# A change to a kernel

A Trainium2 kernel in raw Bass. Each change is traced through the code before it is run; then its result is given, and at the end why.

## The inputs

The reference program's inputs, by name, type and shape:

~~~text
x: float32 [16, 100, 512]
ctx_2048: float32 [16, 361, 512]
mask_BxS2_bk0: bool [16, 361]
g_xattn: float32 [1]
g_ffn: float32 [1]
L0_xattn_norm_w: float32 [512]
L0_xattn_wq: float32 [512, 512]
L0_xattn_wk: float32 [512, 512]
L0_xattn_wv: float32 [512, 512]
L0_xattn_wo: float32 [512, 512]
L0_xattn_wg: float32 [512, 512]
L0_ffn_gate_up_packed: int32 [2816, 64]
L0_ffn_gate_up_scales: float16 [4, 2816]
L0_ffn_down_packed: int32 [512, 176]
L0_ffn_down_scales: float16 [11, 512]
~~~

## The kernel

This version passes the check below. Parts that the changes do not touch are left out, as marked.

~~~python
from contextlib import ExitStack
import numpy as np
import concourse.bass as bass
from concourse import mybir
F32, F32R, BF16, F16 = mybir.dt.float32, mybir.dt.float32r, mybir.dt.bfloat16, mybir.dt.float16
I32, I16, U8 = mybir.dt.int32, mybir.dt.int16, mybir.dt.uint8
ALU = mybir.AluOpType
ACT = mybir.ActivationFunctionType
AXIS_X = mybir.AxisListType.X
B, L, D = 16, 100, 512
M = 361
HEADS, HD = 16, 32
KT = D // 128
NB = 4
# ... lines 15 to 17 left out
HPG = HEADS // HG
TAIL = 96
# ... lines 20 to 24 left out
VW = HD + 2
HALF = D // 2
# ... lines 27 to 30 left out
TG = 320
# ... lines 32 to 40 left out
UP_PIECES, DOWN_PIECES = KINDS.count("u") * (GROUPS - 1), KINDS.count("d") * (GROUPS - 1)
LEFT = [sum(1 if k == "u" else 2 for k in KINDS[:q]) for q in range(len(KINDS) + 1)]
LN_EPS, RMS_EPS = 1e-5, 1e-6
def build(nc, x, ctx_tail, ctx_full, mask, mask_tail, g_xattn, g_ffn, norm_w, wq, wk, wv, wo, wg,
          packed, gu_scales, dn_scales, identity, shifts, x1_dram, gu_dram, dn_dram, out):
    es = ExitStack()
    with es:
        def sem(name):
            return es.enter_context(nc.semaphore(name))
# ... lines 50 to 55 left out
        normw = sb(es, "normw", [128, KT], F32)
# ... lines 57 to 67 left out
        W, raw = {}, {}
        def weight(name):
            hi = sb(phase_a, f"{name}_hi", [128, KT, D], F32R)
            with ExitStack() as arrival:
                raw[name] = sb(arrival, f"{name}_raw", [128, KT, D], F32)
            W[name] = [hi, sb(phase_a, f"{name}_lo", [128, KT, D], F32R)]
# ... lines 74 to 79 stand in the diff
        scale_a = sb(phase_a, "scale_a", [128, 2 * D], F16)
        left = [sb(phase_a, f"left{s}", [128, 2 * D], F32R) for s in range(2)]
        weight("wq")
        weight("wk")
        ctxT = [sb(phase_a, f"ctxT_{half}", [128, KT, KC], F32R) for half in ("hi", "lo")]
        weight("wg")
# ... lines 86 to 99 left out
        weight("wo")
        xa = sb(phase_a, "xa", [L, 2, D], F32)
# ... lines 102 to 104 left out
        gate = [sb(phase_a, f"gate{b}", [L, D], F32) for b in range(NB)]
# ... lines 106 to 110 left out
        def down_tiles(tiles):
            for c in tiles:
                wdn[c] = [sb(phase_b, f"wdn{c}_{half}", [128, D], F32R) for half in ("hi", "lo")]
# ... lines 114 to 119 left out
        mn = [sb(phase_b, f"mn{m}", [128, D], F32) for m in range(3)]
        xb = sb(phase_b, "xb", [128, 3, D], F32)
        xr = [sb(phase_b, "xr0", [128, D], F32)]
# ... lines 123 to 125 left out
        yo = [sb(phase_b, "yo0", [128, D], F32)]
# ... lines 127 to 133 left out
        xr.append(sb(phase_b, "xr1", [128, D], F32))
# ... lines 135 to 144 left out
        yo.append(sb(phase_b, "yo1", [128, D], F32))
# ... lines 146 to 148 left out
        FLAGS = bank[7]
        s_ident = sem("identity_loaded")
        s_shift, s_scales = sem("shifts_loaded"), sem("gate_up_scales_loaded")
        s_mask = sem("mask_loaded")
# ... lines 153 to 158 stand in the diff
        s_whole = {name: sem(f"{name}_hi_done") for name in s_w}
        s_split = {name: sem(f"{name}_split") for name in s_w}
        s_setup = sem("dve_setup")
        s_tanh = sem("gates_tanh")
# ... lines 163 to 202 left out
        HI, LO = 0, 1
# ... lines 204 to 226 left out
        def ring(first, count):
            return slice(first % RING, first % RING + count)
# ... lines 229 to 239 left out
        PASSES = ((HI, HI), (HI, LO), (LO, HI))
# ... lines 241 to 247 left out
        def product_lo_last(out_ap, lhs, rhs, tiles, wait_hi, wait_lo):
            wait_hi()
            for t in range(tiles):
                for p, a in enumerate((HI, LO)):
                    nc.tensor.matmul(out_ap, lhs(a, t), rhs(HI, t), start=t == 0 and p == 0, stop=False)
            last = None
            for t in range(tiles):
                wait_lo(t)
                last = nc.tensor.matmul(out_ap, lhs(HI, t), rhs(LO, t), start=False, stop=t == tiles - 1)
            return last
        HEAD = ["X0", "X1", "X2", "X3", "Q0", "K0"]
        BESIDE = {0: ["Q1", "B0"], 1: ["K1", "T3", "B1"], 2: ["O0"], 3: ["O1", "B2"], 4: ["Q2", "O2"], 5: ["O3", "K2", "T0"],
                  6: ["G0"], 7: ["Q3", "G1"], 8: ["K3", "X0"], 9: ["T1", "G2", "X1"], 10: ["G3", "X2"], 11: ["X3", "K0"],
                  12: ["Q0"], 13: ["T2", "A0"], 14: ["A1"], 15: ["A2"]}
        LOOP_FROM, AHEAD, SCORES_AT = 6, 2, 2
# ... lines 263 to 269 left out
        SPLIT_JOBS = [n for n in CYCLE if n[0] in "XQKABT"]
# ... lines 271 to 278 left out
        SPLIT_OF_LAST = sum(n[0] == "T" for n in OF_LAST)
        def order(c):
            return {0: FIRST_CYCLE, GROUPS: LAST_CYCLE}.get(c, CYCLE) if isinstance(c, int) else CYCLE
        BANK_OF = dict(G0=0, Q3=2, G1=1, K3=0, X0=3, T1=2, G2=1, X1=0, G3=1, X2=0, X3=2, K0=1, Q0=0, T2=2, A0=1, A1=0, A2=2,
# ... lines 283 to 286 left out
        def users(c):
            if not isinstance(c, int) or 0 < c < GROUPS:
# ... lines 289 to 292 left out
        def bank_of(c, name):
            return ({0: BANK_OF_FIRST, GROUPS - 1: BANK_OF_THIRD, GROUPS: BANK_OF_LAST}.get(c, BANK_OF) if isinstance(c, int) else BANK_OF)[name]
        def job_bank(c, name):
            return bank[bank_of(c, name)]
        def split_count(c, name):
            if isinstance(c, int) and c in (0, GROUPS):
                before = len(SPLIT_JOBS) * c - SPLIT_OF_LAST if c else 0
                return before + [n for n in order(c) if n in SPLIT_JOBS].index(name) + 1
# ... lines 301 to 303 left out
        def exists(c, name):
            return not isinstance(c, int) or (1 <= c if name in OF_LAST else 0 <= c < GROUPS)
        def before_in_bank(c, name, number):
            while True:
# ... lines 308 to 312 left out
                if isinstance(c, int) and c < 0:
# ... lines 314 to 317 left out
        def step_ahead(g, i):
            g, i = (g, i + AHEAD) if i + AHEAD < STEPS else (g + 1, i + AHEAD - STEPS)
            return [(g, i)] if not isinstance(g, int) or g < GROUPS else []
        def scores_at(g, i):
# ... lines 322 to 324 left out
            return [(g, hg)] if not isinstance(g, int) or g < GROUPS else []
        def last_step(g, i):
            return (g, i - 1) if i else (g - 1, STEPS - 1)
        def value_cols(name, vh, rows, blk):
            c, half = int(name[1]), "AB".index(name[0])
            cols = slice(HPG * 2 * VW * half, HPG * 2 * VW * (half + 1))
            return vb[vh][rows, c, blk, cols].rearrange("p (h w) -> p h w", w=VW)[:, :, 0:HD]
# ... lines 332 to 334 left out
        FULL_JOBS = [f"V{c}" for c in range(CHUNKS)] + ["X"] + [f"{k}{hg}" for hg in range(HG) for k in "KQT"]
# ... lines 336 to 340 left out
        def _(sp):
# ... lines 342 to 345 left out
                sp.dma_start(xn[:, b, :], x[b]).then_inc(s_x[b], 16)
            sp.dma_start(ident[:, :], identity).then_inc(s_ident, 16)
            sp.dma_start(normw[:, :], norm_w).then_inc(s_normw, 16)
            def load_weight(name, w):
# ... lines 350 to 360 stand in the diff
            sp.dma_start(scale16[:, :], gu_scales).then_inc(s_scales, 16)
            def load_residual(g, b):
                sp.dma_start(xa[:, b % 2, :], x[bass.ds(NB * g + b, 1)].rearrange("o t d -> (o t) d")).then_inc(s_xa[b % 2], 16)
            def load_tokens(g, b):
                sp.wait_ge(s_pj, split_count(g, f"X{b}"))
# ... lines 366 to 383 left out
            def load_piece(g, q):
                sp.dma_start(words[q % 2][:, :], packed[bass.ds(len(KINDS) * g + q, 1), :, :].broadcast_to([4, 32, D]))\
                  .then_inc(s_words[q % 2], 16)
            def load_scales(g, d):
                sp.dma_start(scale[:, :], dn_scales[bass.ds(KINDS.count("d") * g + d, 1), :].broadcast_to([128, 2 * D]))\
                  .then_inc(s_dscale, 16)
            def keep(g, q, r):
                sp.wait_ge(s_left, LEFT[-1] * g + LEFT[q] + r + 1)
                if KINDS[q] == "u":
                    to = gu_dram[bass.ds(KINDS.count("u") * g + KINDS[:q].count("u"), 1), :, :]
                else:
                    to = dn_dram[bass.ds(2 * (KINDS.count("d") * g + KINDS[:q].count("d")) + r, 1), :, :]
                s = (LEFT[q] + r) % 2
                sp.dma_start(to.rearrange("o p c -> (o p) c"), left[s][:, :].bitcast(F32)).then_inc(s_kept[s], 16)
            def behind_decoding(g, q, stage, last):
# ... lines 399 to 403 left out
                if stage == 4 and not (last and "d" not in KINDS[q + 1:]):
                    load_scales(g, KINDS[:q].count("d") + 1)
# ... lines 406 to 412 left out
            def load_down(tiles):
                for c in tiles:
                    for half in range(2):
                        sp.dma_start(wdn[c][half][:, :].bitcast(F32), dn_dram[2 * (c // 2) + half, :, D * (c % 2):D * (c % 2) + D])\
# ... lines 417 to 436 left out
            def cycle(g, last=False):
                for i in range(LOOP_FROM, LOOP_FROM + STEPS):
# ... lines 439 to 442 left out
                    for name in BESIDE[i]:
                        if name[0] == "X" and not last:
# ... lines 445 to 535 left out
        def _(pool):
            nc.gpsimd.memset(halfpow[:, :], -0.5).then_inc(s_pconst, 1)
            nc.gpsimd.memset(ones[:, :], 1.0).then_inc(s_pconst, 1)
            def mask_bias(g):
                wait_apart(pool, s_mraw, 16 * (g + 1))
                if not isinstance(g, int) or g:
                    wait_apart(pool, s_sc, STEPS * g)
                nc.gpsimd.tensor_scalar(mb[:, :], mraw[:, :], 1.0, MASKED, ALU.subtract, ALU.mult).then_inc(s_mb, 1)
            def ctx_lo(g, k):
                pool.wait_ge(s_ctxhi, KT * g + k + 1)
                nc.gpsimd.tensor_tensor(ctxT[LO][:, k, :], ctx_raw[:, k, :], ctxT[HI][:, k, :].bitcast(F32),
                                        ALU.subtract).then_inc(s_ctxlo, 1)
# ... lines 548 to 561 left out
            def weight_lo(name, k):
                pool.wait_ge(s_whole[name], k + 1)
                nc.gpsimd.tensor_tensor(W[name][LO][:, k, :], raw[name][:, k, :], W[name][HI][:, k, :].bitcast(F32), ALU.subtract)\
                  .then_inc(s_split[name], 1)
            nc.gpsimd.memset(vb[HI][:, :, :, :].bitcast(F32), 0.0).then_inc(s_vones, 1)
            nc.gpsimd.memset(vb[LO][:, :, :, :].bitcast(F32), 0.0).then_inc(s_vones, 1)
# ... lines 568 to 570 left out
            for n, (c, first, count, blk) in enumerate((c, *seg) for c in range(CHUNKS) for seg in SEGMENTS[c]):
                wait_apart(pool, s_vones, n + 2)
                nc.gpsimd.memset(vb[HI][first:first + count, c, blk, :].rearrange("p (h w) -> p h w", w=VW)[:, :, HD:HD + 1].bitcast(F32),
                                 1.0).then_inc(s_vones, 1)
            wait_apart(pool, s_vones, VALUES_SET)
            for k in range(KT):
                ctx_lo(0, k)
            mask_bias(0)
# ... lines 579 to 584 stand in the diff
                nc.gpsimd.tensor_tensor(rstd[:, 0:3], var[:, 0:3], halfpow[:, 0:3], ALU.pow).then_inc(s_bpow, 1)
            def hidden_lo(j, t):
                n = FT * j + t
                pool.wait_ge(s_hhi, n + 1)
                cols = ring(TG * j, TG)
                nc.gpsimd.tensor_tensor(hT[t][LO][:, cols], hidden[n % 2][:, :], hT[t][HI][:, cols].bitcast(F32), ALU.subtract)\
# ... lines 591 to 651 left out
        def _(act):
            def weight_hi(name, k):
                if k == 0:
                    act.wait_ge(s_w[name], 16)
                src = raw[name][:, k, :]
                if name in ("wq", "wg"):
                    nc.scalar.activation(W[name][HI][:, k, :], src, ACT.Copy, scale=normw[:, k:k + 1]).then_inc(s_whole[name], 1)
                else:
                    nc.scalar.activation(W[name][HI][:, k, :], src, ACT.Copy).then_inc(s_whole[name], 1)
            def ctx_hi(g, k):
                if k == 0:
                    act.wait_ge(s_ctx, 16 * (g + 1))
                    if not isinstance(g, int) or g:
                        act.wait_ge(s_pj, split_count(g - 1, "K3"))
                nc.scalar.activation(ctxT[HI][:, k, :], ctx_raw[:, k, :], ACT.Copy).then_inc(s_ctxhi, 1)
            def job_hi(c, name):
                n = int(name[1])
                src = job_bank(c, name)
                if name[0] == "G":
                    act.wait_ge(s_g, NB * owner(c, name) + n + 1)
                    if not isinstance(owner(c, name), int) or owner(c, name):
                        act.wait_ge(s_x1st[n], 16 * owner(c, name) + 16)
                    nc.scalar.activation(gate[n][:, :], src[0:L, :], ACT.Tanh, scale=0.5).then_inc(s_gate, 1)
                    return
                act.wait_ge(s_pj, split_count(c, name))
                if name[0] in "AB":
                    for first, count, blk in SEGMENTS[n]:
                        rows = slice(first, first + count)
                        last = nc.scalar.activation(value_cols(name, HI, rows, blk),
                                                    src[rows, 0:HALF].rearrange("p (h d) -> p h d", d=HD), ACT.Copy)
                elif name[0] == "X":
                    last = nc.scalar.activation(xT[HI][:, :, L * n:L * n + L],
                                                src[:, 0:KT * L].rearrange("p (k t) -> p k t", k=KT), ACT.Copy)
                elif name[0] == "Q":
                    last = nc.scalar.activation(qT[HI][:, :], src[:, 0:GT], ACT.Copy, scale=HD ** -0.5)
                elif name[0] == "K":
                    last = nc.scalar.activation(kT[HI][:, :], src[:, 0:KC], ACT.Copy)
                else:
                    last = nc.scalar.activation(oT[HI][:, n, :], src[:, 0:GT], ACT.Copy)
                last.then_inc(s_pjhi, 1)
            def exp_step(g, i):
                n = STEPS * g + i
                act.wait_ge(s_max, n + 1)
                if not isinstance(n, int) or n >= 2:
                    act.wait_ge(s_pt, n - 1)
                for b in range(NB):
                    cols = slice(TAIL * b, TAIL * b + TAIL)
                    last = nc.scalar.activation(probs[i % 2][:, cols], SC[i % HPG][0:L, cols], ACT.Exp, bias=nmax[:, i % 4, b:b + 1])
                last.then_inc(s_exp, 1)
            def probsT_hi(g, i):
                n = STEPS * g + i
                act.wait_ge(s_pt, n + 1)
                if not isinstance(n, int) or n >= 2:
                    act.wait_ge(s_pv, n - 1)
                nc.scalar.activation(pT[i % 2][HI][:, :, :].rearrange("k c t -> k (c t)"), PT[:, 0:CHUNKS * L],
                                     ACT.Copy).then_inc(s_pthi, 1)
            def step(g, i, last=False):
# ... lines 709 to 711 left out
                for job in beside(g, i):
                    if job[1][0] != "O":
                        job_hi(*job)
# ... lines 715 to 726 left out
            act.wait_ge(s_gates, 32)
            nc.scalar.activation(tanhs[:, :], gates[:, :], ACT.Tanh).then_inc(s_tanh, 1)
            act.wait_ge(s_setup, 3)
            act.wait_ge(s_ident, 16)
# ... lines 731 to 750 stand in the diff
                nc.scalar.activation(mT[j % 2][HI][:, :, 128 * m:128 * m + rows],
                                     turned(j, m)[:, 0:KT * rows].rearrange("p (k t) -> p k t", k=KT), ACT.Copy).then_inc(s_mthi, 1)
            def full_hi(b, name):
                act.wait_ge(f_pj, full_count(b, name))
                n = int(name[1:] or 0)
                if name[0] == "V":
                    last = nc.scalar.activation(vb[HI][:, n, 0, :].rearrange("p (h w) -> p h w", w=VW)[:, :, 0:HD],
                                                FJ[:, :].rearrange("p (h d) -> p h d", d=HD), ACT.Copy)
                elif name[0] == "X":
                    last = nc.scalar.activation(xT[HI][:, :, 0:L], FJ[:, 0:KT * L].rearrange("p (k t) -> p k t", k=KT), ACT.Copy)
                elif name[0] == "Q":
                    last = nc.scalar.activation(qT[HI][:, 0:L], FJ[:, 0:L], ACT.Copy, scale=HD ** -0.5)
                elif name[0] == "K":
                    last = nc.scalar.activation(kT[HI][:, :], FJ[:, 0:KC], ACT.Copy)
                else:
                    last = nc.scalar.activation(oT[HI][:, n, 0:L], FJ[:, 0:L], ACT.Copy)
                last.then_inc(f_pjhi, 1)
            def scale_product(j, t, i, k):
# ... lines 769 to 772 left out
                nc.scalar.activation(part[n % 2][i][k][:, :], product_bank(j, t, i, k)[:, 0:TG], ACT.Copy,
                                     scale=scale32[:, t, i, k:k + 1]).then_inc(s_ea, 1)
            def tanh_gate(j, t):
                n = FT * j + t
                act.wait_ge(s_gate_sum, n + 1)
                nc.scalar.activation(tgate[n % 2][:, :], part[n % 2][0][0][:, :], ACT.Tanh, scale=0.5).then_inc(s_tg, 1)
            def hidden_hi(j, t):
# ... lines 780 to 783 left out
                nc.scalar.activation(hT[t][HI][:, ring(TG * j, TG)], hidden[n % 2][:, :], ACT.Copy).then_inc(s_hhi, 1)
# ... lines 785 to 815 left out
            with act.If(tails_do(act)):
                exp_step(0, 0)
                act.wait_ge(s_vones, 2)
                job_hi(0, "A0")
                exp_step(0, 1)
                job_hi(0, "A1")
                job_hi(0, "A2")
                for i in range(LOOP_FROM):
                    step(0, i)
                    for name in ("wg", "wo") if i < KT else ():
                        weight_hi(name, i)
# ... lines 827 to 833 left out
                for part_of in AT_LAST:
                    if part_of == "T3":
                        job_hi(GROUPS, "T3")
                    elif isinstance(part_of, int):
                        ffn_tile(0, part_of)
                rest()
            with act.Else():
                for name in ("wg", "wo"):
                    for k in range(KT):
                        weight_hi(name, k)
                act.wait_ge(s_vones, 2)
                act.wait_ge(s_pjlo, len(HEAD))
                with act.Fori(0, B) as b:
# ... lines 847 to 864 left out
                    nc.scalar.activation(gate[0][:, :], FJ[0:L, :], ACT.Tanh, scale=0.5).then_inc(f_gate, 1)
# ... lines 866 to 874 left out
        def _(dve):
            dve.sem_inc(s_gated, NB)
            nc.vector.memset(mv[:, :, :], 0.0).then_inc(s_setup, 1)
            def weight_lo(name, k):
                dve.wait_ge(s_whole[name], k + 1)
                lo, hi = W[name][LO][:, k, :], W[name][HI][:, k, :].bitcast(F32)
                if name in ("wq", "wg"):
                    last = nc.vector.scalar_tensor_tensor(lo, raw[name][:, k, :], normw[:, k:k + 1], hi, ALU.mult, ALU.subtract)
                else:
                    last = nc.vector.tensor_tensor(lo, raw[name][:, k, :], hi, ALU.subtract)
                last.then_inc(s_split[name], 1)
            def job_lo(c, name):
                n = int(name[1])
                dve.wait_ge(s_pjhi, split_count(c, name))
                src = job_bank(c, name)
                if name[0] in "AB":
                    for first, count, blk in SEGMENTS[n]:
                        rows = slice(first, first + count)
                        last = nc.vector.tensor_tensor(value_cols(name, LO, rows, blk), src[rows, 0:HALF].rearrange("p (h d) -> p h d", d=HD),
                                                       value_cols(name, HI, rows, blk).bitcast(F32), ALU.subtract)
                elif name[0] == "X":
                    last = nc.vector.tensor_tensor(xT[LO][:, :, L * n:L * n + L], src[:, 0:KT * L].rearrange("p (k t) -> p k t", k=KT),
                                                   xT[HI][:, :, L * n:L * n + L].bitcast(F32), ALU.subtract)
                elif name[0] == "Q":
                    last = nc.vector.scalar_tensor_tensor(qT[LO][:, :], src[:, 0:GT], HD ** -0.5, qT[HI][:, :].bitcast(F32),
                                                          ALU.mult, ALU.subtract)
                elif name[0] == "K":
                    last = nc.vector.tensor_tensor(kT[LO][:, :], src[:, 0:KC], kT[HI][:, :].bitcast(F32), ALU.subtract)
                else:
                    last = nc.vector.tensor_tensor(oT[LO][:, n, :], src[:, 0:GT], oT[HI][:, n, :].bitcast(F32), ALU.subtract)
                last.then_inc(s_pjlo, 1)
            def layer_stats(g, b):
# ... lines 907 to 912 left out
                nc.vector.tensor_scalar(var[0:L, b:b + 1], mv[0:L, b, 1:2], 1.0 + RMS_EPS, LN_EPS * RMS_EPS, ALU.mult, ALU.add)\
                  .then_inc(s_ln, 1)
            def normalise(g, b):
                dve.wait_ge(s_pow, NB * g + b + 1)
                nc.vector.tensor_scalar(xn[:, b, :], xn[:, b, :], mv[0:L, b, 0:1], rstd[0:L, b:b + 1], ALU.subtract, ALU.mult)\
                  .then_inc(s_xn, 1)
            def row_max(g, i):
                dve.wait_ge(s_sc, STEPS * g + i + 1)
                nc.vector.tensor_reduce(nmax[:, i % 4, :], SC[i % HPG][0:L, 0:KC].rearrange("t (b k) -> t b k", b=NB),
                                        AXIS_X, ALU.max, negate=True).then_inc(s_max, 1)
            def probsT_lo(g, i):
                dve.wait_ge(s_pthi, STEPS * g + i + 1)
                nc.vector.tensor_tensor(pT[i % 2][LO][:, :, :].rearrange("k c t -> k (c t)"), PT[:, 0:CHUNKS * L],
                                        pT[i % 2][HI][:, :, :].rearrange("k c t -> k (c t)").bitcast(F32), ALU.subtract)\
                  .then_inc(s_ptlo, 1)
            def attn_norm(g, i):
# ... lines 929 to 933 left out
                nc.vector.tensor_tensor(o[hg % 2][:, :, HD * h:HD * h + HD], pv[:, :, 0:HD],
                                        rinv[:, i % 4, :].unsqueeze(2).broadcast_to([L, NB, HD]), ALU.mult).then_inc(s_on, 1)
            def output(g, b):
# ... lines 937 to 939 left out
                nc.vector.scalar_tensor_tensor(gate[b][:, :], gate[b][:, :], 1.0, job_bank(g + 1, f"O{b}")[0:L, :],
                                               ALU.add, ALU.mult).then_inc(s_gated, 1)
                dve.wait_ge(s_gated, NB + n + 1)
                dve.wait_ge(s_xa[b % 2], 32 * g + 16 * (b // 2 + 1))
                nc.vector.scalar_tensor_tensor(gate[b][:, :], gate[b][:, :], coef_a[0:L, bass.ds(n, 1)], xa[:, b % 2, :],
                                               ALU.mult, ALU.add).then_inc(s_x1, 1)
            def step(g, i, last=False, cycle=None):
# ... lines 947 to 952 left out
                if not isinstance(g, int) or g or i:
                    attn_norm(*last_step(g, i))
                for ahead in step_ahead(g, i):
                    row_max(*ahead)
# ... lines 957 to 963 left out
                for c, name in beside(g, i):
                    if name[0] == "O":
                        output(c - 1, int(name[1]))
                    elif name[0] != "G":
                        job_lo(c, name)
# ... lines 969 to 986 left out
                normalise(0, b)
            dve.wait_ge(s_flags, 1)
            nc.vector.tensor_reduce(headmax[:, :], FLAGS[0:1, B:2 * B], AXIS_X, ALU.max).then_inc(s_setup, 1)
            dve.wait_ge(s_setup, 6)
# ... lines 991 to 1004 stand in the diff
            job_lo(0, "K0")
            SIGN, MAGNITUDE = 0x80008000 - (1 << 32), 0x0E000E00
            def decode(g, q, stage):
                n, d = len(KINDS) * g + q, KINDS.count("d") * g + KINDS[:q].count("d")
                word, code = words[q % 2], fp4[:, :]
                down = KINDS[q] == "d"
                if stage == 0:
                    dve.wait_ge(s_words[q % 2], 16 * (len(KINDS) // 2 * g + q // 2 + 1))
                    nc.vector.tensor_scalar(word[:, :], word[:, :], shift[:, 0:1], None, ALU.logical_shift_left).then_inc(s_shifted, 1)
                    if down:
                        dve.wait_ge(s_dscale, 16 * (d + 1))
                        nc.vector.tensor_scalar(scale_a[:, :].bitcast(I16), scale[:, :].bitcast(I16), -2, None,
                                                ALU.bitwise_and).then_inc(s_scale, 1)
                elif stage == 1:
# ... lines 1019 to 1021 left out
                    if down:
                        dve.wait_ge(s_scale, d + 1)
                        nc.vector.tensor_tensor(scale[:, :], scale[:, :], scale_a[:, :], ALU.subtract).then_inc(s_scaleb, 1)
# ... lines 1025 to 1027 left out
                elif stage == 3:
# ... lines 1029 to 1031 left out
                    if down:
                        nc.vector.tensor_tensor(left[m % 2][:, :], code.bitcast(F16), scale_a[:, :], ALU.mult).then_inc(s_left, 1)
                    else:
                        nc.vector.tensor_copy(left[m % 2][:, :], code.bitcast(F16)).then_inc(s_left, 1)
                elif down:
# ... lines 1037 to 1039 left out
                    nc.vector.tensor_tensor(left[m % 2][:, :], code.bitcast(F16), scale[:, :], ALU.mult).then_inc(s_left, 1)
            def scales_cast():
                dve.wait_ge(s_shift, 16)
                dve.wait_ge(s_scales, 16)
                nc.vector.tensor_scalar(scale32[:, :, :, :].rearrange("p t i k -> p (t i k)"), scale16[:, :], FP4_UNIT, None,
                                        ALU.mult).then_inc(s_unit, 1)
# ... lines 1046 to 1059 left out
            def ffn_normalise(j, m):
# ... lines 1061 to 1063 left out
                for g in range(KT):
                    cols = slice(128 * g, 128 * g + 128)
                    last = nc.vector.tensor_scalar(mn[m][0:rows, cols].rearrange("t (e p) -> t p e", e=4),
                                                   xb[0:rows, m, cols].rearrange("t (p e) -> t p e", e=4), mv[0:rows, m, 0:1],
                                                   rstd[0:rows, m:m + 1], ALU.subtract, ALU.mult)
                last.then_inc(s_mn, 1)
            def mT_lo(j, m):
                rows = ROWS[m]
                dve.wait_ge(s_mthi, 3 * j + m + 1)
                nc.vector.tensor_tensor(mT[j % 2][LO][:, :, 128 * m:128 * m + rows],
                                        turned(j, m)[:, 0:KT * rows].rearrange("p (k t) -> p k t", k=KT),
                                        mT[j % 2][HI][:, :, 128 * m:128 * m + rows].bitcast(F32), ALU.subtract).then_inc(s_mtlo, 1)
            def full_lo(b, name):
                dve.wait_ge(f_pjhi, full_count(b, name))
                n = int(name[1:] or 0)
                if name[0] == "V":
                    cols = [vb[half][:, n, 0, :].rearrange("p (h w) -> p h w", w=VW)[:, :, 0:HD] for half in (HI, LO)]
                    last = nc.vector.tensor_tensor(cols[LO], FJ[:, :].rearrange("p (h d) -> p h d", d=HD), cols[HI].bitcast(F32), ALU.subtract)
                elif name[0] == "X":
                    last = nc.vector.tensor_tensor(xT[LO][:, :, 0:L], FJ[:, 0:KT * L].rearrange("p (k t) -> p k t", k=KT),
                                                   xT[HI][:, :, 0:L].bitcast(F32), ALU.subtract)
                elif name[0] == "Q":
                    last = nc.vector.scalar_tensor_tensor(qT[LO][:, 0:L], FJ[:, 0:L], HD ** -0.5, qT[HI][:, 0:L].bitcast(F32),
                                                          ALU.mult, ALU.subtract)
                elif name[0] == "K":
                    last = nc.vector.tensor_tensor(kT[LO][:, :], FJ[:, 0:KC], kT[HI][:, :].bitcast(F32), ALU.subtract)
                else:
                    last = nc.vector.tensor_tensor(oT[LO][:, n, 0:L], FJ[:, 0:L], oT[HI][:, n, 0:L].bitcast(F32), ALU.subtract)
                last.then_inc(f_pjlo, 1)
            def scale_add(j, t, i, k):
# ... lines 1094 to 1097 left out
                nc.vector.scalar_tensor_tensor(onto, product_bank(j, t, i, k)[:, 0:TG], scale32[:, t, i, k:k + 1], onto,
                                               ALU.mult, ALU.add).then_inc(s_ed, 1)
            def gated(j, t):
# ... lines 1101 to 1104 left out
                nc.vector.scalar_tensor_tensor(hidden[n % 2][:, :], tgate[n % 2][:, :], 1.0, part[n % 2][0][0][:, :], ALU.add, ALU.mult)\
                  .then_inc(s_sg, 1)
            def times_up(j, t):
# ... lines 1108 to 1110 left out
                nc.vector.tensor_tensor(hidden[n % 2][:, :], hidden[n % 2][:, :], part[n % 2][1][0][:, :], ALU.mult).then_inc(s_h, 1)
            def mean_square(n):
                slot, rows = n % 2, OTILES[n]
                dve.wait_ge(s_sq, n + 1)
                nc.vector.tensor_scalar(ms[0:rows, slot:slot + 1], ssq[0:rows, slot:slot + 1], 1.0 / D, RMS_EPS * (2 / FP4_UNIT) ** 2,
                                        ALU.mult, ALU.add).then_inc(s_ms, 1)
            def output_tile(n):
                slot, rows = n % 2, OTILES[n]
                dve.wait_ge(s_rr, n + 1)
                nc.vector.tensor_scalar(coef_y[0:rows, slot:slot + 1], rrms[0:rows, slot:slot + 1], tanhs[0:rows, 1:2], None,
                                        ALU.mult).then_inc(s_cy, 1)
                dve.wait_ge(s_cy, n + 1)
                dve.wait_ge(s_xr[slot], 16 * (n // 2 + 1))
                nc.vector.scalar_tensor_tensor(yo[slot][0:rows, :], bank[6 + slot][0:rows, :], coef_y[0:rows, slot:slot + 1],
                                               xr[slot][0:rows, :], ALU.mult, ALU.add).then_inc(s_yo, 1)
# ... lines 1126 to 1145 left out
            def rest():
# ... lines 1147 to 1151 left out
                times_up(FGROUPS - 1, FT - 1)
                for n in tiles_done(FGROUPS, 0):
                    output_tile(n)
                for n in TILES_BESIDE[FGROUPS]:
# ... lines 1156 to 1163 stand in the diff
                    step(0, i)
                    if i < KT:
                        weight_lo("wg", i)
                scales_cast()
# ... lines 1168 to 1174 left out
                for part_of in AT_LAST:
                    if part_of == "H":
                        attn_norm(GROUPS - 1, STEPS - 1)
                    elif part_of == "T3":
                        job_lo(GROUPS, "T3")
                    elif isinstance(part_of, int):
                        ffn_tile(0, part_of)
                    else:
# ... lines 1183 to 1188 stand in the diff
                dve.wait_ge(s_vones, VALUES_SET)
                dve.wait_ge(s_mb, 1)
                for half in range(2):
                    nc.vector.memset(ctxT[half][:, :, M:KC].bitcast(F32), 0.0).then_inc(f_ctx, 1)
# ... lines 1193 to 1196 left out
                with dve.Fori(0, B) as b:
                    dve.wait_ge(f_load, 48 * b + 48)
                    nc.vector.tensor_scalar(mb[:, 0:M], mraw[:, 0:M], 1.0, MASKED, ALU.subtract, ALU.mult).then_inc(f_bias, 1)
# ... lines 1200 to 1203 left out
                    nc.vector.tensor_scalar(var[0:L, 0:1], mv[0:L, 0, 1:2], 1.0 + RMS_EPS, LN_EPS * RMS_EPS, ALU.mult, ALU.add)\
                      .then_inc(f_ln, 1)
                    dve.wait_ge(f_pow, b + 1)
                    nc.vector.tensor_scalar(xn[:, 0, :], xa[:, 0, :], mv[0:L, 0, 0:1], rstd[0:L, 0:1], ALU.subtract, ALU.mult)\
                      .then_inc(f_xn, 1)
                    dve.wait_ge(f_ctxhi, b + 1)
                    for k in range(KT):
                        last = nc.vector.tensor_tensor(ctxT[LO][:, k, 0:M], ctx_raw[:, k, 0:M], ctxT[HI][:, k, 0:M].bitcast(F32),
                                                       ALU.subtract)
# ... lines 1213 to 1215 left out
                    for hg in range(HG):
                        full_lo(b, f"K{hg}")
                        full_lo(b, f"Q{hg}")
                        for h in range(HPG):
# ... lines 1220 to 1223 left out
                            nc.vector.tensor_tensor(pT[0][LO][:, :, :].rearrange("k c t -> k (c t)"), PT[:, 0:CHUNKS * L],
                                                    pT[0][HI][:, :, :].rearrange("k c t -> k (c t)").bitcast(F32), ALU.subtract)\
# ... lines 1226 to 1229 left out
                            nc.vector.tensor_scalar(o[0][:, 0, HD * h:HD * h + HD], PV[0:L, 0:HD], rinv[:, h, 0:1], None, ALU.mult)\
# ... lines 1231 to 1234 left out
                    nc.vector.scalar_tensor_tensor(gate[1][:, :], gate[0][:, :], 1.0, FO[0:L, :], ALU.add, ALU.mult)\
                      .then_inc(f_gated, 1)
                    dve.wait_ge(f_gated, b + 1)
                    nc.vector.scalar_tensor_tensor(xa[:, 0, :], gate[1][:, :], coef_a[0:L, bass.ds(b, 1)], xa[:, 0, :],
                                                   ALU.mult, ALU.add).then_inc(f_x1, 1)
# ... lines 1240 to 1256 left out
        def _(pe):
            def open_bank(c, name, number):
                before = before_in_bank(c, name, number)
                if before is None:
                    return
                c, other = before
# ... lines 1263 to 1271 left out
            def job(c, name):
# ... lines 1273 to 1275 left out
                if name[0] in "AB":
                    cols = slice(HALF * "AB".index(name[0]), HALF * "AB".index(name[0]) + HALF)
                    last = product(dst[:, 0:HALF], lambda a, k: ctxT[a][:, k, CHUNK * n:CHUNK * n + CHUNK],
                                   lambda a, k: W["wv"][a][:, k, cols], KT)
                elif name[0] == "K":
                    weights, context = (lambda a, k: W["wk"][a][:, k, 128 * n:128 * n + 128]), (lambda a, k: ctxT[a][:, k, :])
# ... lines 1282 to 1286 left out
                elif name[0] == "X":
# ... lines 1288 to 1290 left out
                elif name[0] == "Q":
                    weights, tokens = (lambda a, k: W["wq"][a][:, k, 128 * n:128 * n + 128]), (lambda a, k: xT[a][:, k, :])
# ... lines 1293 to 1301 left out
                elif name[0] == "G":
                    last = product(dst[0:L, :], lambda a, k: xT[a][:, k, L * n:L * n + L], lambda a, k: W["wg"][a][:, k, :], KT)
                    last.then_inc(s_g, 1)
                    return
                else:
                    pe.wait_ge(s_pjhi, split_count(c, "T3"))
                    for k in range(KT):
                        for half in (HI, LO):
                            nc.tensor.matmul(dst[0:L, :], oT[HI][:, k, L * n:L * n + L], W["wo"][half][:, k, :],
                                             start=k == 0 and half == HI, stop=False)
                    pe.wait_ge(s_pjlo, split_count(c, "T3"))
                    for k in range(KT):
                        last = nc.tensor.matmul(dst[0:L, :], oT[LO][:, k, L * n:L * n + L], W["wo"][HI][:, k, :],
# ... lines 1315 to 1318 left out
            def scores(g, hg):
# ... lines 1320 to 1327 left out
                for p, (qh, kh) in enumerate(PASSES):
                    if p == 1:
                        pe.wait_ge(s_pjlo, split_count(g, behind))
                    for b in range(NB):
                        keys = slice(TAIL * b, TAIL * b + TAIL)
                        for h in range(HPG):
                            rows = slice(HD * h, HD * h + HD)
# ... lines 1335 to 1339 left out
            def transpose_probs(g, i):
                n = STEPS * g + i
                pe.wait_ge(s_exp, n + 1)
                if not isinstance(n, int) or n:
# ... lines 1344 to 1347 left out
            def attend(g, i):
# ... lines 1349 to 1352 left out
                if not isinstance(n, int) or n:
# ... lines 1354 to 1359 left out
            def step(g, i, last=False):
                transpose_probs(g, i)
                if not isinstance(g, int) or g or i:
                    attend(*last_step(g, i))
                for ahead in scores_at(g, i):
                    scores(*ahead)
                if isinstance(g, int) and (g, i) == (0, 5):
# ... lines 1367 to 1372 stand in the diff
                    transpose_tile(0, TURNED_AT[i])
                if last and i in FIRST_AT:
                    ffn_tile(0, FIRST_AT[i], True)
            pe.wait_ge(s_pconst, 2)
            pe.wait_ge(s_setup, 5)
            nc.tensor.matmul(FLAGS[0:L, 0:2 * B], ones[0:B, :], flagdiag[:, :, :].rearrange("p f b -> p (f b)"), start=True, stop=True)\
              .then_inc(s_flags, 1)
            pe.wait_ge(s_ident, 16)
            for b in range(NB):
# ... lines 1382 to 1388 stand in the diff
                wait_apart(pe, s_mn, 3 * j + m + 1)
                if j == 2 and m == 0:
                    pe.wait_ge(s_mtlo, 6)
                elif j != 1 and (j or m):
# ... lines 1393 to 1410 left out
            def full_job(b, name):
# ... lines 1412 to 1416 left out
                if name[0] == "V":
                    last = product(FJ[:, :], lambda a, k: ctxT[a][:, k, CHUNK * n:CHUNK * n + CHUNK],
                                   lambda a, k: W["wv"][a][:, k, :], KT)
                elif name[0] == "X":
# ... lines 1421 to 1423 left out
                elif name[0] == "Q":
                    last = product(FJ[:, 0:L], lambda a, k: W["wq"][a][:, k, 128 * n:128 * n + 128],
                                   lambda a, k: xT[a][:, k, 0:L], KT)
                elif name[0] == "K":
                    last = product(FJ[:, 0:KC], lambda a, k: W["wk"][a][:, k, 128 * n:128 * n + 128],
# ... lines 1429 to 1433 left out
            def products(j, t, i, beside_attention):
# ... lines 1435 to 1438 left out
                for k in range(KT):
                    open_bank_of(FT * j + t, KT * i + k, beside_attention)
                    for half in (HI, LO):
                        last = nc.tensor.matmul(product_bank(j, t, i, k)[:, 0:TG], wgu[t][:, k, 128 * i:128 * i + 128], mT[j % 2][half][:, k, :],
                                                start=half == HI, stop=half == LO)
                    last.then_inc(s_gu, 1)
            def down(n, c):
                rows, slot = OTILES[n], n % 2
                cols = ring(128 * n, rows)
# ... lines 1448 to 1452 left out
                for p, (a, b) in enumerate(PASSES):
                    last = nc.tensor.matmul(bank[6 + slot][0:rows, :], hT[c][a][:, cols], wdn[c][b][:, :],
# ... lines 1455 to 1475 left out
            with pe.If(tails_do(pe)):
                scores(0, 0)
                pe.wait_ge(s_split["wv"], KT)
                job(0, "A0")
# ... lines 1480 to 1485 stand in the diff
                with pe.Fori(0, GROUPS - 1) as g:
                    for i in range(LOOP_FROM, STEPS):
                        step(g, i)
                    for i in range(LOOP_FROM):
# ... lines 1490 to 1492 left out
                for part_of in AT_LAST:
                    if part_of == "H":
                        attend(GROUPS - 1, STEPS - 1)
                    elif isinstance(part_of, int):
                        ffn_tile(0, part_of, True)
                    else:
# ... lines 1499 to 1506 stand in the diff
                        full_job(b, name)
                    pe.wait_ge(f_bias, b + 2)
                    for hg in range(HG):
                        full_job(b, f"K{hg}")
                        full_job(b, f"Q{hg}")
                        pe.wait_ge(f_pjlo, full_count(b, f"Q{hg}"))
                        for h in range(HPG):
                            rows = slice(HD * h, HD * h + HD)
# ... lines 1515 to 1534 left out
                    product(FJ[0:L, :], lambda a, k: xT[a][:, k, 0:L], lambda a, k: W["wg"][a][:, k, :], KT).then_inc(f_g, 1)
                    product(FO[0:L, :], lambda a, k: oT[a][:, k, 0:L], lambda a, k: W["wo"][a][:, k, :], KT).then_inc(f_o, 1)
# ... lines 1537 to 1542 left out
INPUTS = ("x", "ctx_tail", "ctx_full", "mask", "mask_tail", "g_xattn", "g_ffn", "norm_w", "wq", "wk", "wv", "wo", "wg",
# ... lines 1544 to 1549 left out
def lay_out(inputs):
# ... lines 1551 to 1562 left out
    down = np.ascontiguousarray(a["L0_ffn_down_packed"].T).view(np.int16).reshape(FF // 8, D, 2).transpose(0, 2, 1).reshape(FT, 32, D)
    down = np.pad(down, ((0, 2 * DOWN_PIECES - FT), (0, 0), (0, 0))).reshape(DOWN_PIECES, 2, 32, D).transpose(0, 2, 1, 3).reshape(DOWN_PIECES, 32, 1024)
# ... lines 1565 to 1567 left out
    dn_scales = np.pad(a["L0_ffn_down_scales"], ((0, 2 * DOWN_PIECES - FT), (0, 0))).reshape(DOWN_PIECES, 2 * D)
    shifts = 12 - 4 * (np.arange(128).reshape(128, 1) // 32)
    return {
        "x": a["x"], "ctx_tail": tail, "ctx_full": ctx_t, "mask": keep, "mask_tail": keep[:, M - TAIL:].reshape(GROUPS, KC),
        "g_xattn": a["g_xattn"], "g_ffn": a["g_ffn"], "norm_w": a["L0_xattn_norm_w"].reshape(KT, 128).T,
        **{n: a[f"L0_xattn_{n}"].T for n in ("wq", "wk", "wv", "wo", "wg")},
# ... lines 1574 to 1577 left out
def kernel(**inputs):
# ... lines 1579 to 1587 left out
    args.append(nc.dram_tensor("x1_scratch", (B, L, D), F32, kind="Internal").ap())
    args.append(nc.dram_tensor("gate_up_scratch", (UP_PIECES, 128, 2 * D), F32, kind="Internal").ap())
    args.append(nc.dram_tensor("down_scratch", (2 * DOWN_PIECES, 128, 2 * D), F32, kind="Internal").ap())
    args.append(nc.dram_tensor("out_x", (B, L, D), F32, kind="ExternalOutput").ap())
# ... lines 1592 to 1594 left out
~~~

## The check

Each version is built for the chip and then run in the instruction-level simulator with its race detector on. The run must end, and the outputs must be finite and agree with the reference within bounds. A version can fail by a data race, a semaphore race, a deadlock, NaN or inf, wrong values, a read of memory that it has not written, or a refusal by the build. The simulator fills memory that was never written with NaN and refuses most reads of bytes that still belong to an earlier tile.

## Change 1, to the kernel above

~~~diff
--- before.py
+++ after.py
@@ -74,6 +74,7 @@
         weight("wv")
         ctx_raw = sb(phase_a, "ctx_raw", [128, KT, KC], F32)
         xn = sb(phase_a, "xn", [L, NB, D], F32)
+        FIRST, OTHERS = slice(0, 128), slice(128, D)
         words = [sb(phase_a, f"words{s}", [128, D], I32) for s in range(2)]
         fp4 = sb(phase_a, "fp4", [128, D], I32)
         scale = sb(phase_a, "scale", [128, 2 * D], F16)
@@ -153,6 +154,7 @@
         s_normw = sem("norm_w_loaded")
         s_gates = sem("gate_scalars_loaded")
         s_w = {name: sem(f"{name}_loaded") for name in ("wq", "wk", "wv", "wg", "wo")}
+        s_others = {name: sem(f"{name}_other_columns_loaded") for name in ("wq", "wk")}
         s_x = [sem(f"x_loaded{b}") for b in range(NB)]
         s_x1st = [sem(f"x1_stored{b}") for b in range(NB)]
         s_ctx, s_mraw = sem("ctx_loaded"), sem("tail_mask_loaded")
@@ -350,11 +352,15 @@
                 sp.dma_start(raw[name][:, :, :], w.rearrange("(k p) n -> p k n", p=128)).then_inc(s_w[name], 16)
             def load_tail_mask(g):
                 sp.dma_start(mraw[:, :], mask_tail[bass.ds(g, 1), :].broadcast_to([128, KC])).then_inc(s_mraw, 16)
-            load_weight("wq", wq)
+            def load_columns(name, w, cols, loaded):
+                sp.dma_start(raw[name][:, :, cols], w.rearrange("(k p) n -> p k n", p=128)[:, :, cols]).then_inc(loaded, 16)
+            load_columns("wq", wq, FIRST, s_w["wq"])
             sp.dma_start(ctx_raw[:, :, :], ctx_tail[0]).then_inc(s_ctx, 16)
+            load_columns("wk", wk, FIRST, s_w["wk"])
             sp.dma_start(mraw[:, :], mask_tail[0:1, :].broadcast_to([128, KC])).then_inc(s_mraw, 16)
-            load_weight("wk", wk)
             load_weight("wv", wv)
+            load_columns("wq", wq, OTHERS, s_others["wq"])
+            load_columns("wk", wk, OTHERS, s_others["wk"])
             load_weight("wg", wg)
             load_weight("wo", wo)
             sp.dma_start(shift[:, :], shifts).then_inc(s_shift, 16)
@@ -579,6 +585,10 @@
             for k in (0, 1):
                 weight_lo("wv", k)
             for k in range(KT):
+                pool.wait_ge(s_whole["wk"], k + 2)
+                nc.gpsimd.tensor_tensor(W["wk"][LO][:, k, OTHERS], raw["wk"][:, k, OTHERS], W["wk"][HI][:, k, OTHERS].bitcast(F32), ALU.subtract)\
+                  .then_inc(s_split["wk"], 1)
+            for k in range(KT):
                 weight_lo("wo", k)
             def ffn_rstd(j):
                 pool.wait_ge(s_bln, 3 * j + 3)
@@ -731,20 +741,26 @@
             for f in range(2):
                 nc.scalar.activation(flagdiag[:, f, :], ident[0:B, 0:B], ACT.Copy, scale=flags[:, f:f + 1]).then_inc(s_setup, 1)
             act.wait_ge(s_normw, 16)
+            def queries_hi(cols, loaded):
+                act.wait_ge(loaded, 16)
+                for k in range(KT):
+                    nc.scalar.activation(W["wq"][HI][:, k, cols], raw["wq"][:, k, cols], ACT.Copy, scale=normw[:, k:k + 1])\
+                      .then_inc(s_whole["wq"], 1)
+            queries_hi(FIRST, s_w["wq"])
+            for b in range(NB):
+                job_hi(0, f"X{b}")
+            act.wait_ge(s_w["wk"], 16)
+            nc.scalar.activation(W["wk"][HI][:, :, FIRST], raw["wk"][:, :, FIRST], ACT.Copy).then_inc(s_whole["wk"], 1)
             for k in range(KT):
-                weight_hi("wq", k)
-                if k >= 2:
-                    job_hi(0, f"X{k - 2}")
-            for k in range(KT):
-                if k < 2:
-                    job_hi(0, f"X{k + 2}")
                 ctx_hi(0, k)
-            for k in range(KT):
-                weight_hi("wk", k)
+            job_hi(0, "Q0")
             for k in range(KT):
                 weight_hi("wv", k)
-            job_hi(0, "Q0")
             job_hi(0, "K0")
+            queries_hi(OTHERS, s_others["wq"])
+            act.wait_ge(s_others["wk"], 16)
+            for k in range(KT):
+                nc.scalar.activation(W["wk"][HI][:, k, OTHERS], raw["wk"][:, k, OTHERS], ACT.Copy).then_inc(s_whole["wk"], 1)
             def mT_hi(j, m):
                 act.wait_ge(s_mt, 3 * j + m + 1)
                 rows = ROWS[m]
@@ -991,14 +1007,17 @@
             nc.vector.tensor_scalar(tailsdo[:, :], headmax[:, :], -1.0, 1.0, ALU.mult, ALU.add).then_inc(s_setup, 1)
             dve.wait_ge(s_tanh, 1)
             nc.vector.tensor_scalar(coef_a[0:L, :], FLAGS[0:L, 0:B], tanhs[0:L, 0:1], 0.5, ALU.mult, ALU.mult).then_inc(s_setup, 1)
-            for k in range(KT):
-                weight_lo("wq", k)
-                if k >= 2:
-                    job_lo(0, f"X{k - 2}")
-            for b in (2, 3):
+            def queries_lo(cols, before):
+                for k in range(KT):
+                    dve.wait_ge(s_whole["wq"], before + k + 1)
+                    nc.vector.scalar_tensor_tensor(W["wq"][LO][:, k, cols], raw["wq"][:, k, cols], normw[:, k:k + 1],
+                                                   W["wq"][HI][:, k, cols].bitcast(F32), ALU.mult, ALU.subtract).then_inc(s_split["wq"], 1)
+            queries_lo(FIRST, 0)
+            for b in range(NB):
                 job_lo(0, f"X{b}")
-            for k in range(KT):
-                weight_lo("wk", k)
+            dve.wait_ge(s_whole["wk"], 1)
+            nc.vector.tensor_tensor(W["wk"][LO][:, :, FIRST], raw["wk"][:, :, FIRST], W["wk"][HI][:, :, FIRST].bitcast(F32), ALU.subtract)\
+              .then_inc(s_split["wk"], 1)
             job_lo(0, "Q0")
             for k in (2, 3):
                 weight_lo("wv", k)
@@ -1156,8 +1175,9 @@
                     mean_square(n)
                     output_tile(n)
             with dve.If(tails_do(dve)):
-                for i in range(AHEAD):
-                    row_max(0, i)
+                row_max(0, 0)
+                queries_lo(OTHERS, KT)
+                row_max(0, 1)
                 for c in range(CHUNKS):
                     job_lo(0, f"A{c}")
                 for i in range(LOOP_FROM):
@@ -1183,6 +1203,7 @@
                         output(GROUPS - 1, int(part_of[1]))
                 rest()
             with dve.Else():
+                queries_lo(OTHERS, KT)
                 for k in range(KT):
                     weight_lo("wg", k)
                 dve.wait_ge(s_pjlo, len(HEAD))
@@ -1367,6 +1388,8 @@
                     pe.wait_ge(s_split["wg"], KT)
                 for c, name in beside(g, i):
                     job(c, name)
+                if isinstance(g, int) and (g, i) == (0, 0):
+                    pe.wait_ge(s_split["wk"], 1 + KT)
                 if last and i in TURNED_AT:
                     if i == min(TURNED_AT):
                         pe.wait_ge(s_gate, NB * (GROUPS - 1) + 2)
@@ -1382,7 +1405,7 @@
                 job(0, f"X{b}")
             pe.wait_ge(s_split["wq"], KT)
             job(0, "Q0")
-            pe.wait_ge(s_split["wk"], KT)
+            pe.wait_ge(s_split["wk"], 1)
             job(0, "K0")
             def transpose_tile(j, m):
                 rows = ROWS[m]
@@ -1480,6 +1503,7 @@
                 job(0, "A1")
                 pe.wait_ge(s_vones, VALUES_SET)
                 job(0, "A2")
+                pe.wait_ge(s_split["wq"], 2 * KT)
                 for i in range(LOOP_FROM):
                     step(0, i)
                 pe.wait_ge(s_split["wo"], KT)
@@ -1499,8 +1523,8 @@
                         job(GROUPS, part_of)
                 rest()
             with pe.Else():
-                for name in ("wv", "wg", "wo"):
-                    pe.wait_ge(s_split[name], KT)
+                for name, parts in (("wq", 2 * KT), ("wk", 1 + KT), ("wv", KT), ("wg", KT), ("wo", KT)):
+                    pe.wait_ge(s_split[name], parts)
                 pe.wait_ge(s_pjlo, len(HEAD))
                 with pe.Fori(0, B) as b:
                     for name in FULL_JOBS[0:CHUNKS + 1]:
~~~

### Trace

1. The hunks, in order.
 - Names `FIRST = slice(0, 128)` and `OTHERS = slice(128, D)`.
 - A semaphore pair `s_others` for wq and wk.
 - SP: wq and wk each arrive in two column parts; the full wk load goes.
 - Pool: four `tensor_tensor` on wk `OTHERS`, before the wo loop.
 - ACT: the head is reordered; wq in 4+4 pieces, wk in 1+4.
 - DVE: head reordered; `queries_lo(FIRST, 0)`, one wk `FIRST` instruction, and `queries_lo(OTHERS, KT)` in both branches.
 - PE: waits of 1 and 1+KT on `s_split["wk"]`, KT and 2*KT on `s_split["wq"]`; the Else waits for both.

2. Where the bytes lie. In `weight`, `raw[name]` is entered on `arrival`, which closes before the `_lo` tile is made. If the allocator reuses the freed space, LO lies on raw and the subtraction runs in place. So every LO write must come after the DMA into those columns and after ACT's read of them. Both tiles have shape [128, 4, 512] and 4-byte elements, so column c of block k has one address in both. A write to columns 0 to 127 leaves columns 128 to 511 alone, and an arriving `OTHERS` DMA touches none of the LO `FIRST` bytes.

3. Arrival. `s_w["wq"]` now reaches 16 from the `FIRST` part alone, and `s_others["wq"]` has its own count. Could a wait of 16 be met by a mix of two DMAs? The Trainium skill's DMA page warns about two in-flight DMAs sharing one semaphore. Here four semaphores serve four loads, so each 16 means one whole load. ACT's `act.wait_ge(loaded, 16)` stands before each `queries_hi` loop, `act.wait_ge(s_w["wk"], 16)` before wk `FIRST`, and `act.wait_ge(s_others["wk"], 16)` before the last loop. No printed use of `weight_hi("wq", ...)` or `weight_hi("wk", ...)` remains. Each engine gets few descriptors: 128 x 4 runs over 16 engines is 32, far below 65,535.

4. wq counts. ACT raises `s_whole["wq"]` to 1..4 for `FIRST`, then 5..8 for `OTHERS`. DVE waits `before + k + 1`: 1..4, then 5..8. At k=0 of the second call the wait is 5, which is ACT's block 0 of `OTHERS`; at k=3 it is 8. `s_split["wq"]` has only DVE as incrementer in the printed code. PE's wait for KT=4 before Q0 is therefore met by exactly the four `FIRST` pieces, and Q0 reads columns `128 * n` with n=0, i.e. 0:128. DVE's read of `normw` follows ACT's `act.wait_ge(s_normw, 16)` through `s_whole`.

5. wk counts. ACT: 1 for `FIRST` (all four k at once), then 2..5. Pool waits `k + 2`: 2, 3, 4, 5, matching block k each time. DVE waits 1. `s_split["wk"]` gets 1 from DVE and 4 from Pool, total 5 = `1 + KT`.

6. Can a Pool increment meet PE's `pe.wait_ge(s_split["wk"], 1)` instead of DVE's? Pool's first needs `s_whole["wk"]` at 2. ACT gives that only after `job_hi(0, "K0")`, whose `act.wait_ge(s_pj, split_count(c, name))` needs count 6 (X0 to X3, Q0, K0), raised by PE's K0. PE issues K0 after the very wait in question. So Pool's increments are ordered behind that wait, and only DVE's can satisfy it. The wait of 5 needs all five.

7. First users of the later columns. Q1 is in `BESIDE[0]`, run in step (0, 0); `pe.wait_ge(s_split["wq"], 2 * KT)` stands just before that loop. K1 is in `BESIDE[1]`. The wait for 5 comes after the jobs of step (0, 0), which are Q1 and B0, so K1 in step (0, 1) follows it. `beside` and `scores_at` are left out, but the shown constants put the scores of the second head group after Q1 and K1. In the Else the loop waits for 8, 5, 4, 4, 4 before any `full_job`.

8. Deadlock in the head. ACT: wq `FIRST` (needs only DMA), X0..X3, wk `FIRST`, ctx, Q0, wv, K0, wq `OTHERS`, wk `OTHERS`. DVE: wq `FIRST` lo, X0..X3 lo, wk `FIRST` lo, Q0 lo, wv 2 and 3, K0 lo. PE: X0..X3, Q0, K0. The order X, Q0, K0 agrees on all three, so `s_pj`, `s_pjhi` and `s_pjlo` keep their meaning against `split_count`. If X2 must wait for the bank of X0, DVE's X0 lo depends only on wq `FIRST` and ACT's X0 hi, neither waiting on X2. K0 needs the context low halves: Pool runs them before its weight work, behind ACT's `ctx_hi`, which precedes Q0. DVE's wv waits come after Q0 lo, and ACT does wv right after Q0 hi, before K0. No circle.

9. Pool's queue. `weight_lo("wv", 0)` and 1, then the four wk pieces, then wo. The wk pieces wait on ACT's K0 hi, which needs PE's K0 and thus DVE's wk `FIRST`; nothing there needs Pool's later work. The wo pieces wait on ACT's `weight_hi("wo", i)` in steps 0..3, or in the Else. PE wants wk 5 after step (0, 0); Pool delivers it from ACT work issued before the If. Clear.

10. DVE branch. `row_max(0, 0)`, then `queries_lo(OTHERS, KT)`, then `row_max(0, 1)`. The first needs `scores(0, 0)`, the PE's first instruction group in the If. The middle needs `s_whole["wq"]` up to 8, which ACT issues before the branch. ACT's `exp_step(0, 1)` waits for `s_max` 2 and merely comes later. PE's wait for 8 stands after A2; if A2 needed a bank from an A lo, DVE reaches those without any step. The Else order is also satisfiable.

11. Overlap of accesses. While PE reads LO wk 0:128 for K0, Pool cannot yet write, by step 6. Later DVE writes LO wq 128:512 while PE runs scores and A jobs, which read none of it. ACT's HI `OTHERS` writes may fall beside a Q0 read, on disjoint columns. Reuse of phase A memory is in left-out lines; PE itself waits for 8 and 5, so work ordered behind Q and K jobs is ordered behind the new readers.

12. Operands. The Pool subtraction has SBUF inputs only, as GpSimd requires. The 3-D pieces step one partition in dim 0 and elements afterwards. DVE's two SBUF inputs and its `normw` pointer start at partition 0, so the different-quadrant hang on the Trainium skill's VectorE page does not arise. SBUF does not grow; two semaphores are added, and the total in use is not shown.

13. Weighing. No fault appears in the printed lines. The riskiest new access is PE's K0 reading LO wk after a count of only 1 on a semaphore with two incrementers; ACT's wait on `s_pj` in `job_hi(0, "K0")` closes it by holding Pool back. What remains open is left-out code that might count on the old totals, and a semaphore limit. The forecast is a pass.

Verdict before the run: it passes the check (chance of passing: 85 in 100).

### Result

The version passed the check. It also gave the right result on a Trainium2 chip.

## Why change 1 passed

A near version failed with a semaphore race:

~~~text
SemaphoreRace: Activation (I-1768) waits for semaphore $106 wq_loaded >= 16, which can be met by SP (I-61) (incremented it to 16) and also by SP (I-66) (incremented it to 32): on hardware the wait may pass after either.
~~~

From that version to this one:

~~~diff
--- before.py
+++ after.py
@@ -155,4 +155,5 @@
         s_gates = sem("gate_scalars_loaded")
         s_w = {name: sem(f"{name}_loaded") for name in ("wq", "wk", "wv", "wg", "wo")}
+        s_others = {name: sem(f"{name}_other_columns_loaded") for name in ("wq", "wk")}
         s_x = [sem(f"x_loaded{b}") for b in range(NB)]
         s_x1st = [sem(f"x1_stored{b}") for b in range(NB)]
@@ -352,13 +353,13 @@
             def load_tail_mask(g):
                 sp.dma_start(mraw[:, :], mask_tail[bass.ds(g, 1), :].broadcast_to([128, KC])).then_inc(s_mraw, 16)
-            def load_columns(name, w, cols):
-                sp.dma_start(raw[name][:, :, cols], w.rearrange("(k p) n -> p k n", p=128)[:, :, cols]).then_inc(s_w[name], 16)
-            load_columns("wq", wq, FIRST)
+            def load_columns(name, w, cols, loaded):
+                sp.dma_start(raw[name][:, :, cols], w.rearrange("(k p) n -> p k n", p=128)[:, :, cols]).then_inc(loaded, 16)
+            load_columns("wq", wq, FIRST, s_w["wq"])
             sp.dma_start(ctx_raw[:, :, :], ctx_tail[0]).then_inc(s_ctx, 16)
-            load_columns("wk", wk, FIRST)
+            load_columns("wk", wk, FIRST, s_w["wk"])
             sp.dma_start(mraw[:, :], mask_tail[0:1, :].broadcast_to([128, KC])).then_inc(s_mraw, 16)
             load_weight("wv", wv)
-            load_columns("wq", wq, OTHERS)
-            load_columns("wk", wk, OTHERS)
+            load_columns("wq", wq, OTHERS, s_others["wq"])
+            load_columns("wk", wk, OTHERS, s_others["wk"])
             load_weight("wg", wg)
             load_weight("wo", wo)
@@ -741,10 +742,10 @@
                 nc.scalar.activation(flagdiag[:, f, :], ident[0:B, 0:B], ACT.Copy, scale=flags[:, f:f + 1]).then_inc(s_setup, 1)
             act.wait_ge(s_normw, 16)
-            def queries_hi(cols, count):
-                act.wait_ge(s_w["wq"], count)
+            def queries_hi(cols, loaded):
+                act.wait_ge(loaded, 16)
                 for k in range(KT):
                     nc.scalar.activation(W["wq"][HI][:, k, cols], raw["wq"][:, k, cols], ACT.Copy, scale=normw[:, k:k + 1])\
                       .then_inc(s_whole["wq"], 1)
-            queries_hi(FIRST, 16)
+            queries_hi(FIRST, s_w["wq"])
             for b in range(NB):
                 job_hi(0, f"X{b}")
@@ -757,6 +758,6 @@
                 weight_hi("wv", k)
             job_hi(0, "K0")
-            queries_hi(OTHERS, 32)
-            act.wait_ge(s_w["wk"], 32)
+            queries_hi(OTHERS, s_others["wq"])
+            act.wait_ge(s_others["wk"], 16)
             for k in range(KT):
                 nc.scalar.activation(W["wk"][HI][:, k, OTHERS], raw["wk"][:, k, OTHERS], ACT.Copy).then_inc(s_whole["wk"], 1)
~~~

The easiest place to break is arrival. wq and wk each come as two DMAs, and ACT starts on the `FIRST` columns while the `OTHERS` load may be in flight. The right version gives each part its own count: `load_columns("wq", wq, FIRST, s_w["wq"])` against `load_columns("wq", wq, OTHERS, s_others["wq"])`, and `queries_hi` waits 16 on the one it was passed.

The near version put both parts on `s_w[name]` and told them apart by 16 and 32. The message names ACT's wait I-1768 on `wq_loaded >= 16`, met by SP I-61 (to 16) or I-66 (to 32). That wait is likely `queries_hi(FIRST, 16)`. Counting SP's loads, I-61 and I-66 are likely the wq `FIRST` and `OTHERS` loads. Nothing makes SP hold the second until ACT has passed the first wait or the first load has completed.

The deciding rule is in the message and in the Trainium skill's DMA page: engines finish independently, so with two DMAs on one semaphore the later one's increments can fill the count before the earlier has landed. wk had the same shape, which the message does not name.

The count `s_split["wk"]`, which DVE and Pool both raise and on which PE waits part-way, holds because Pool's pieces follow ACT's `job_hi(0, "K0")`, behind PE's wait for 1.

The trace in hindsight. The forecast was right. Step 3 decided it: it asked whether two DMAs could mix in one wait of 16 and closed that with four semaphores for four loads, exactly what the near version lacked. Step 6 closed the part-way wait on `s_split["wk"]`. Recounted: wq 4 and 8, wk 1 and 5, head count 6, 32 data runs per engine. One sentence of step 11 is false, harmlessly: ACT's `OTHERS` writes cannot fall beside the Q0 read, because they follow `job_hi(0, "K0")`, which waits for PE's K0, and PE issues K0 after Q0. Step 6's 6 uses `split_count` with the left-out `FIRST_CYCLE`, though `HEAD` agrees; steps 7, 10 and 11 lean on left-out `beside`, `scores_at`, bank and reuse lines. The pass settles, for the checker, the doubts of step 13 about old totals and the semaphore limit.

To carry over. When one load is split into two DMAs so that work can start on the first part, check that each part has its own semaphore, or that the second is issued only after the wait on the first has passed or after the first has completed; thresholds of 16 and 32 on one semaphore do not tell them apart.
